# Expert 0 of the MoE moved wholly into the drain rounds of the attention pipeline, with a second PSUM bank for its early down projections

A Trainium2 kernel in raw Bass, reviewed for correctness before it was run.

## The reference

~~~python
import numpy as np
import jax
import jax.numpy as jnp
def _softmax(x, axis=-1):
    return jax.nn.softmax(x, axis=axis)
def _gelu(x):
    return jax.nn.gelu(x, approximate=True)
def _silu(x):
    return jax.nn.silu(x)
def _sigmoid(x):
    return jax.nn.sigmoid(x)
def _layernorm(x, axis=-1, eps=1e-05):
    m = jnp.mean(x, axis=axis, keepdims=True)
    v = jnp.var(x, axis=axis, keepdims=True)
    return (x - m) / jnp.sqrt(v + eps)
def _scatter_add(tgt, idx, src, axis=0):
    return tgt.at[idx].add(src)
def _segment_sum(src, seg, n):
    return jax.ops.segment_sum(src, seg, n)
kernel_name = 'mk_vit_tower_d1_tok_img768_r4_cf57db'
def setup_inputs(seed: int=0):
    np.random.seed(seed)
    _w = jnp.asarray
    def _rec_inputs():
        import jax
        import jax.numpy as jnp
        _rk = jax.random.key(seed)
        x = -0.00016672 + 0.999947 * jax.random.normal(jax.random.fold_in(_rk, 1), (32, 96, 96, 3), jnp.float32)
        return x
    x = _rec_inputs()
    def _L0_tok_setup():
        import jax, jax.numpy as jnp
        import numpy as np
        P = 16
        def _extract_patches(images, p):
            B, H, W, C = images.shape
            gh, gw = (H // p, W // p)
            x = images.reshape(B, gh, p, gw, p, C)
            x = x.transpose(0, 1, 3, 2, 4, 5)
            return x.reshape(B, gh * gw, p * p * C)
        key = jax.random.key(seed)
        k1, k2, k3 = jax.random.split(key, 3)
        B, H, Wd, C = (64, 96, 96, 3)
        dims = 192
        patch_dim = P * P * C
        num_patches = H // P * (Wd // P)
        images = jax.random.normal(k1, (B, H, Wd, C), dtype=jnp.float32)
        W = jax.random.normal(k2, (patch_dim, dims), dtype=jnp.float32) * patch_dim ** (-0.5)
        b = jnp.zeros((dims,), dtype=jnp.float32)
        emb_table = jax.random.normal(k3, (num_patches + 2, dims), dtype=jnp.float32) * 0.02
        return {'images': images, 'W': W, 'b': b, 'emb_table': emb_table}
    _L0_tok_all = _L0_tok_setup()
    _L0_tok_in = {k: v for k, v in _L0_tok_all.items() if k in ('W', 'b', 'emb_table')}
    del _L0_tok_all
    def _L0_attn_setup():
        import jax, jax.numpy as jnp
        import numpy as np
        NUM_HEADS = 12
        NUM_LANDMARKS = 64
        PINV_ITERS = 6
        def moore_penrose_iter_pinv(x, iters=PINV_ITERS):
            abs_x = jnp.abs(x)
            col = abs_x.sum(axis=-1)
            row = abs_x.sum(axis=-2)
            z = jnp.swapaxes(x, -1, -2) / (jnp.max(col) * jnp.max(row))
            I = jnp.eye(x.shape[-1], dtype=x.dtype)
            for _ in range(iters):
                xz = x @ z
                z = 0.25 * z @ (13.0 * I - xz @ (15.0 * I - xz @ (7.0 * I - xz)))
            return z
        def _reference_tuple_inner(x, w_qkv, w_proj, b_proj):
            B, N, C = x.shape
            H = NUM_HEADS
            m = NUM_LANDMARKS
            d = C // H
            scale = d ** (-0.5)
            original_N = N
            rem = N % m
            if rem > 0:
                x = jnp.pad(x, ((0, 0), (m - rem, 0), (0, 0)))
                N = x.shape[1]
            qkv = x @ w_qkv.T
            q, k, v = jnp.split(qkv, 3, axis=-1)
            to_heads = lambda t: t.reshape(B, N, H, d).transpose(0, 2, 1, 3)
            q, k, v = (to_heads(q), to_heads(k), to_heads(v))
            q = q * scale
            l = N // m
            q_landmarks = q.reshape(B, H, m, l, d).mean(axis=3)
            k_landmarks = k.reshape(B, H, m, l, d).mean(axis=3)
            sim1 = jnp.einsum('bhnd,bhmd->bhnm', q, k_landmarks)
            sim2 = jnp.einsum('bhid,bhjd->bhij', q_landmarks, k_landmarks)
            sim3 = jnp.einsum('bhmd,bhnd->bhmn', q_landmarks, k)
            attn1 = jax.nn.softmax(sim1, axis=-1)
            attn2 = jax.nn.softmax(sim2, axis=-1)
            attn3 = jax.nn.softmax(sim3, axis=-1)
            attn2_inv = moore_penrose_iter_pinv(attn2, PINV_ITERS)
            attn = attn1 @ attn2_inv @ attn3
            out = attn1 @ (attn2_inv @ (attn3 @ v))
            out = out.transpose(0, 2, 1, 3).reshape(B, N, C)
            out = out[:, -original_N:]
            out = out @ w_proj.T + b_proj
            return (out, attn)
        key = jax.random.key(seed)
        k1, k2, k3, k4 = jax.random.split(key, 4)
        B, N, C = (2, 512, 192)
        x = jax.random.normal(k1, (B, N, C), dtype=jnp.float32)
        w_qkv = jax.random.normal(k2, (3 * C, C), dtype=jnp.float32) * 0.02
        w_proj = jax.random.normal(k3, (C, C), dtype=jnp.float32) * 0.02
        b_proj = jax.random.normal(k4, (C,), dtype=jnp.float32) * 0.02
        return {'x': x, 'w_qkv': w_qkv, 'w_proj': w_proj, 'b_proj': b_proj}
    _L0_attn_all = _L0_attn_setup()
    _L0_attn_in = {k: v for k, v in _L0_attn_all.items() if k in ('w_qkv', 'w_proj', 'b_proj')}
    del _L0_attn_all
    def _L0_ffn_setup():
        import jax, jax.numpy as jnp
        import numpy as np
        EPS = 1e-05
        def _ln(x, g, b):
            m = jnp.mean(x, axis=-1, keepdims=True)
            v = jnp.mean((x - m) ** 2, axis=-1, keepdims=True)
            return (x - m) / jnp.sqrt(v + EPS) * g + b
        key = jax.random.key(seed)
        ks = jax.random.split(key, 16)
        B, S, D, H, E, K = (32, 128, 192, 12, 8, 2)
        Dff = 4 * D
        s = 0.02
        return {'x': jax.random.normal(ks[0], (B, S, D), dtype=jnp.float32), 'ln1_g': jnp.ones((D,), jnp.float32), 'ln1_b': jnp.zeros((D,), jnp.float32), 'in_proj_w': jax.random.normal(ks[1], (3 * D, D), jnp.float32) * s, 'in_proj_b': jnp.zeros((3 * D,), jnp.float32), 'out_proj_w': jax.random.normal(ks[2], (D, D), jnp.float32) * s, 'out_proj_b': jnp.zeros((D,), jnp.float32), 'ln2_g': jnp.ones((D,), jnp.float32), 'ln2_b': jnp.zeros((D,), jnp.float32), 'router_w': jax.random.normal(ks[3], (E, D), jnp.float32) * s, 'router_b': jnp.zeros((E,), jnp.float32), 'w1': jax.random.normal(ks[4], (E, D, Dff), jnp.float32) * s, 'b1': jnp.zeros((E, Dff), jnp.float32), 'w2': jax.random.normal(ks[5], (E, Dff, D), jnp.float32) * s, 'b2': jnp.zeros((E, D), jnp.float32)}
    _L0_ffn_all = _L0_ffn_setup()
    _L0_ffn_in = {k: v for k, v in _L0_ffn_all.items() if k in ('ln1_g', 'ln1_b', 'in_proj_w', 'in_proj_b', 'out_proj_w', 'out_proj_b', 'ln2_g', 'ln2_b', 'router_w', 'router_b', 'w1', 'b1', 'w2', 'b2')}
    del _L0_ffn_all
    return {'x': x, 'L0_tok_W': _L0_tok_in['W'], 'L0_tok_b': _L0_tok_in['b'], 'L0_tok_emb_table': _L0_tok_in['emb_table'], 'L0_attn_w_qkv': _L0_attn_in['w_qkv'], 'L0_attn_w_proj': _L0_attn_in['w_proj'], 'L0_attn_b_proj': _L0_attn_in['b_proj'], 'L0_ffn_ln1_g': _L0_ffn_in['ln1_g'], 'L0_ffn_ln1_b': _L0_ffn_in['ln1_b'], 'L0_ffn_in_proj_w': _L0_ffn_in['in_proj_w'], 'L0_ffn_in_proj_b': _L0_ffn_in['in_proj_b'], 'L0_ffn_out_proj_w': _L0_ffn_in['out_proj_w'], 'L0_ffn_out_proj_b': _L0_ffn_in['out_proj_b'], 'L0_ffn_ln2_g': _L0_ffn_in['ln2_g'], 'L0_ffn_ln2_b': _L0_ffn_in['ln2_b'], 'L0_ffn_router_w': _L0_ffn_in['router_w'], 'L0_ffn_router_b': _L0_ffn_in['router_b'], 'L0_ffn_w1': _L0_ffn_in['w1'], 'L0_ffn_b1': _L0_ffn_in['b1'], 'L0_ffn_w2': _L0_ffn_in['w2'], 'L0_ffn_b2': _L0_ffn_in['b2']}
def reference(x, L0_tok_W, L0_tok_b, L0_tok_emb_table, L0_attn_w_qkv, L0_attn_w_proj, L0_attn_b_proj, L0_ffn_ln1_g, L0_ffn_ln1_b, L0_ffn_in_proj_w, L0_ffn_in_proj_b, L0_ffn_out_proj_w, L0_ffn_out_proj_b, L0_ffn_ln2_g, L0_ffn_ln2_b, L0_ffn_router_w, L0_ffn_router_b, L0_ffn_w1, L0_ffn_b1, L0_ffn_w2, L0_ffn_b2):
    import jax
    import jax.numpy as jnp
    def _L0_tok_ref(images, W, b, emb_table):
        import jax, jax.numpy as jnp
        import numpy as np
        P = 16
        def _extract_patches(images, p):
            B, H, W, C = images.shape
            gh, gw = (H // p, W // p)
            x = images.reshape(B, gh, p, gw, p, C)
            x = x.transpose(0, 1, 3, 2, 4, 5)
            return x.reshape(B, gh * gw, p * p * C)
        patches = _extract_patches(images, P)
        x = jnp.einsum('bnd,de->bne', patches, W) + b
        cls = jnp.zeros_like(x[:, :1, :])
        x = jnp.concatenate([cls, x], axis=1)
        n_tok = x.shape[1]
        pos = emb_table[:n_tok]
        return x + pos[None]
    def _L0_attn_ref(x, w_qkv, w_proj, b_proj):
        import jax, jax.numpy as jnp
        import numpy as np
        NUM_HEADS = 12
        NUM_LANDMARKS = 64
        PINV_ITERS = 6
        def moore_penrose_iter_pinv(x, iters=PINV_ITERS):
            abs_x = jnp.abs(x)
            col = abs_x.sum(axis=-1)
            row = abs_x.sum(axis=-2)
            z = jnp.swapaxes(x, -1, -2) / (jnp.max(col) * jnp.max(row))
            I = jnp.eye(x.shape[-1], dtype=x.dtype)
            for _ in range(iters):
                xz = x @ z
                z = 0.25 * z @ (13.0 * I - xz @ (15.0 * I - xz @ (7.0 * I - xz)))
            return z
        def _reference_tuple_inner(x, w_qkv, w_proj, b_proj):
            B, N, C = x.shape
            H = NUM_HEADS
            m = NUM_LANDMARKS
            d = C // H
            scale = d ** (-0.5)
            original_N = N
            rem = N % m
            if rem > 0:
                x = jnp.pad(x, ((0, 0), (m - rem, 0), (0, 0)))
                N = x.shape[1]
            qkv = x @ w_qkv.T
            q, k, v = jnp.split(qkv, 3, axis=-1)
            to_heads = lambda t: t.reshape(B, N, H, d).transpose(0, 2, 1, 3)
            q, k, v = (to_heads(q), to_heads(k), to_heads(v))
            q = q * scale
            l = N // m
            q_landmarks = q.reshape(B, H, m, l, d).mean(axis=3)
            k_landmarks = k.reshape(B, H, m, l, d).mean(axis=3)
            sim1 = jnp.einsum('bhnd,bhmd->bhnm', q, k_landmarks)
            sim2 = jnp.einsum('bhid,bhjd->bhij', q_landmarks, k_landmarks)
            sim3 = jnp.einsum('bhmd,bhnd->bhmn', q_landmarks, k)
            attn1 = jax.nn.softmax(sim1, axis=-1)
            attn2 = jax.nn.softmax(sim2, axis=-1)
            attn3 = jax.nn.softmax(sim3, axis=-1)
            attn2_inv = moore_penrose_iter_pinv(attn2, PINV_ITERS)
            attn = attn1 @ attn2_inv @ attn3
            out = attn1 @ (attn2_inv @ (attn3 @ v))
            out = out.transpose(0, 2, 1, 3).reshape(B, N, C)
            out = out[:, -original_N:]
            out = out @ w_proj.T + b_proj
            return (out, attn)
        return _reference_tuple_inner(x, w_qkv, w_proj, b_proj)[0]
    def _L0_ffn_ref(x, ln1_g, ln1_b, in_proj_w, in_proj_b, out_proj_w, out_proj_b, ln2_g, ln2_b, router_w, router_b, w1, b1, w2, b2):
        import jax, jax.numpy as jnp
        import numpy as np
        EPS = 1e-05
        def _ln(x, g, b):
            m = jnp.mean(x, axis=-1, keepdims=True)
            v = jnp.mean((x - m) ** 2, axis=-1, keepdims=True)
            return (x - m) / jnp.sqrt(v + EPS) * g + b
        B, S, D = x.shape
        H = 12
        Dh = D // H
        E = router_w.shape[0]
        K = 2
        x2 = _ln(x, ln1_g, ln1_b)
        qkv = x2 @ in_proj_w.T + in_proj_b
        q, k, v = jnp.split(qkv, 3, axis=-1)
        q = q.reshape(B, S, H, Dh)
        k = k.reshape(B, S, H, Dh)
        v = v.reshape(B, S, H, Dh)
        scores = jnp.einsum('bqhd,bkhd->bhqk', q, k) / jnp.sqrt(jnp.float32(Dh))
        attn = jax.nn.softmax(scores, axis=-1)
        ao = jnp.einsum('bhqk,bkhd->bqhd', attn, v).reshape(B, S, D)
        ao = ao @ out_proj_w.T + out_proj_b
        x = x + ao
        xm = _ln(x, ln2_g, ln2_b).reshape(B * S, D)
        T = B * S
        logits = xm @ router_w.T + router_b
        probs = jax.nn.softmax(logits, axis=-1)
        topw, topi = jax.lax.top_k(probs, K)
        topw = topw / jnp.sum(topw, axis=-1, keepdims=True)
        combine = jnp.zeros((T, E), xm.dtype).at[jnp.arange(T)[:, None], topi].add(topw)
        out = jnp.zeros_like(xm)
        for e in range(E):
            h = jax.nn.gelu(xm @ w1[e] + b1[e], approximate=False)
            y = h @ w2[e] + b2[e]
            out = out + combine[:, e:e + 1] * y
        x = x + out.reshape(B, S, D)
        return x
    h = _L0_tok_ref(x, L0_tok_W, L0_tok_b, L0_tok_emb_table)
    h = h + _L0_attn_ref(_layernorm(h, axis=-1), L0_attn_w_qkv, L0_attn_w_proj, L0_attn_b_proj)
    h = h + _L0_ffn_ref(_layernorm(h, axis=-1), L0_ffn_ln1_g, L0_ffn_ln1_b, L0_ffn_in_proj_w, L0_ffn_in_proj_b, L0_ffn_out_proj_w, L0_ffn_out_proj_b, L0_ffn_ln2_g, L0_ffn_ln2_b, L0_ffn_router_w, L0_ffn_router_b, L0_ffn_w1, L0_ffn_b1, L0_ffn_w2, L0_ffn_b2)
    return h
_drawn_inputs = setup_inputs
def setup_inputs(seed=0):
    import zlib
    import numpy as np
    out = dict(_drawn_inputs(seed))
    spreads = {'L0_tok_b': (0.0, 0.1),
     'L0_ffn_ln1_g': (1.0, 0.6),
     'L0_ffn_ln1_b': (0.0, 0.8),
     'L0_ffn_in_proj_b': (0.0, 0.491),
     'L0_ffn_out_proj_b': (0.0, 0.1),
     'L0_ffn_ln2_g': (1.0, 0.6),
     'L0_ffn_ln2_b': (0.0, 0.683),
     'L0_ffn_router_b': (0.0, 0.338),
     'L0_ffn_b1': (0.0, 0.723),
     'L0_ffn_b2': (0.0, 0.327)}
    factors = {'L0_ffn_in_proj_w': 5.293, 'L0_ffn_out_proj_w': 3.159}
    for name, (base, spread) in spreads.items():
        noise = np.random.default_rng([zlib.crc32(name.encode()), seed]).standard_normal(out[name].shape)
        drawn = base * np.exp(spread * noise) if base else spread * noise
        out[name] = jnp.asarray(drawn.astype(out[name].dtype))
    for name, factor in factors.items():
        out[name] = (out[name] * factor).astype(out[name].dtype)
    return out
~~~

## The kernel before

This version passed the check below.

Parts that the change does not touch are left out, as marked.

~~~python
from contextlib import ExitStack
import numpy as np
import concourse.bass as bass
from concourse import mybir
F32 = mybir.dt.float32
F32R = mybir.dt.float32r
ALU = mybir.AluOpType
ACT = mybir.ActivationFunctionType
AX = mybir.AxisListType
IMAGES, GRID, PATCH, D = 32, 6, 16, 192
TOK = GRID * GRID + 1
PADS = 64 - TOK
S = TOK + 1
NB = 3
R = NB * S
T = -(-IMAGES // NB)
FIRST_IMAGE = [min(NB * t, IMAGES - NB) for t in range(T)]
PD = PATCH * PATCH * 3
PC = PD // 128
H, DH = 12, 16
HC, CH = 4, 3
KB = D - 128
ONES = KB
AUG = KB + 7
GROUPS = T * H
ITERS = 6
SLOTS = 2 * ITERS
E, DFF = 8, 768
FC = DFF // 128
EPS = 1e-5
MASK = -(2.0 ** 40)
ROOT = float(np.float32(np.sqrt(PADS)))
C_ID, C_IDW, C_NEG, C_W, C_WINV, C_HALF = 0, 128, 243, 357, 358, 359
C_COLS = 360
def build(nc, patches, pos, consts, aug1, aug2, w_tok, b_tok, row_mask, wqk1, wv1, wproj1, wqk2, wv2,
          wproj2, router, w1, b1, w2, b2, affine, out):
    with ExitStack() as ctx:
        early = ExitStack()
        first = ExitStack()
        def sb(name, shape, dtype=F32, stack=ctx):
            return stack.enter_context(nc.sbuf_tensor(name, shape, dtype))
        def psum(name, shape):
            return ctx.enter_context(nc.psum_tensor(name, shape, F32))
        def sem(name):
            return ctx.enter_context(nc.semaphore(name))
        def sems(name, n):
            return [sem(f"{name}{i}") for i in range(n)]
        cst = sb("cst", [128, C_COLS])
        ident = cst[:, C_ID:C_ID + 128]
# ... lines 50 to 55 left out
        wv_2 = [sb(f"wv1{k}", [128, D]) for k in range(2)]
        wtok = sb("wtok", [128, PC, D], stack=first)
        btok = sb("btok", [1, D], stack=first)
        rmask = sb("rmask", [1, R], stack=first)
        post = sb("post", [R, D], stack=first)
        pt = sb("pt", [128, PC * R], stack=first)
        wqk = [[sb(f"wqk0{k}", [128, 2, CH * 128], stack=first) for k in range(2)], wqk_2]
        wv = [[sb(f"wv0{k}", [128, D], stack=first) for k in range(2)], wv_2]
        first.close()
        XF = [sb(f"xf_{s}", [R, HC, R]) for s in range(CH)]
        xm_hi = sb("xm_hi", [128, T * R], F32R)
# ... lines 67 to 73 left out
        aff = sb("aff", [128, 8])
        b1t = sb("b1t", [128, E, FC])
        nrm = sb("nrm", [R, D])
        stats = sb("stats", [R, 6])
# ... lines 78 to 120 left out
        xm_end = sb("xm_end", [128, T * R], F32R)
        hf = [sb(f"hf{k}", [128, NB * R]) for k in range(2)]
        w1t = [[sb(f"w1t{p}{k}", [128, DFF]) for k in range(2)] for p in range(2)]
        w2t = [sb(f"w2t{p}", [128, FC, D]) for p in range(2)]
        gall = sb("gall", [R, GROUPS, R], stack=early)
        X = [sb(f"x_{s}", [R, HC, R], stack=early) for s in range(CH)]
        P = [sb(f"p_{s}", [R, HC, R], stack=early) for s in range(CH)]
        Y = [sb(f"y_{s}", [R, HC, R], stack=early) for s in range(CH)]
        W = [sb(f"w_{s}", [R, HC, R], stack=early) for s in range(CH)]
        early.close()
        w1_hi = [[sb(f"w1_hi{p}{k}", [128, DFF], F32R) for k in range(2)] for p in range(2)]
        w1_lo = [[sb(f"w1_lo{p}{k}", [(128, KB)[k], DFF], F32R) for k in range(2)] for p in range(2)]
        w2_hl = [sb(f"w2_hl{p}", [128, FC, 2 * D], F32R) for p in range(2)]
        h_hi = [sb(f"h_hi{k}", [128, FC, NB * R], F32R) for k in range(2)]
        h_lo = [sb(f"h_lo{k}", [128, FC, NB * R], F32R) for k in range(2)]
        bank = [psum(f"bank{i}", [128, 512]) for i in range(8)]
        scp, btp, gp, avp, f0, f1 = bank[0:3], bank[3], bank[4], bank[5], bank[6], bank[7]
        inv_bank, f = bank[0:3], bank[3:8]
        h_bank, y_bank = [*bank[0:3], f1], [*bank[3:6], f0]
        consts_in = sem("consts_in")
        weights_in = sem("weights_in")
# ... lines 142 to 164 left out
        b_xp, b_acc, b_var, b_rstd, b_pool, b_step = sem("b_xp"), sem("b_acc"), sem("b_var"), sem("b_rstd"), sem("b_pool"), sem("b_step")
        b_norm, b_xmt_ps, b_xmt_sb, b_xmall = sem("b_norm"), sem("b_xmt_ps"), sem("b_xmt_sb"), sem("b_xmall")
        b_router_ps, b_lg, b_lsh, b_pe8 = sem("b_router_ps"), sem("b_lg"), sem("b_lsh"), sem("b_pe8")
        c_step = sem("c_step")
# ... lines 169 to 176 left out
        y_ps = sems("y_ps", 2)
        y_used = sems("y_used", 4)
        BLOCKS = [(0, 3), (3, 3), (6, 3), (9, 2)]
        Y_USES = [len([j for j in range(T) if j % 4 == b]) for b in range(4)]
        Y_TILES = [[j for k in (b, b + 2) for j in range(BLOCKS[k][0], sum(BLOCKS[k]))] for b in range(2)]
        W1_SPLITS, W2_SPLITS, XM_SPLITS = 4, 2, 4
        started = sem("started")
        primed = [prt_sb, av_sb, v_sb, k_sb, *sub_done, *exp_done, *g_ps, *x_done, *half_ps,
                  low_done, *gelu_done, *y_ps, *y_used]
        def at(semaphore, count):
            count = count + 1 if any(semaphore is x for x in primed) else count
            return max(count, 0) if isinstance(count, int) else count
        def gate(eng):
            eng.nop(nofuse=True)
        block = ctx.enter_context(nc.Block())
        def heads(b, n, m=HC):
            return b[0:R, 0:m * n].rearrange("p (j n) -> p j n", n=n)
        def rounds(eng, one):
            for g in range(3):
                one(g, True, g >= 1, g >= 2, False)
            with eng.Fori(3, T - 1) as g:
                one(g, True, True, True, True)
            one(T - 1, True, True, True, True)
            for g in range(T, T + 3):
                one(g, False, g < T + 1, g < T + 2, True)
        def passes(eng, one):
            one(-2, False, False, True)
            one(-1, False, True, True)
            with eng.Fori(0, T - 2) as t:
                one(t, True, True, True)
            one(T - 2, True, True, False)
            one(T - 1, True, False, False)
        EARLY_BLOCKS = 3
        EARLY_TILES = sum(BLOCKS[EARLY_BLOCKS - 1])
        EARLY_CHUNKS = EARLY_BLOCKS * FC
        hid = [("hidden", n) for n in range(EARLY_CHUNKS)]
        dwn = [("down", n) for n in range(EARLY_TILES)]
        early_units = {}
        def place_units(units, g, k0, k1):
            for n, unit in enumerate(units):
                early_units.setdefault((g, k0 + n * (k1 - k0) // len(units)), []).append(unit)
        place_units(hid[0:2 * FC], T, 0, 8)
        place_units(dwn[0:3], T, 8, SLOTS)
        place_units(hid[2 * FC:], T + 1, 1, 7)
        place_units(dwn[3:6], T + 1, 7, 10)
        place_units(dwn[6:8], T + 1, 10, SLOTS)
        place_units(dwn[8:], T + 2, 1, 2)
        def experts(eng, expert):
            expert(0, 0, 0, (3,))
            with eng.Fori(0, E // 2 - 1) as i:
                expert(2 * i + 1, 1, i, (0, 1, 2, 3))
                expert(2 * i + 2, 0, i + 1, (0, 1, 2, 3))
            expert(E - 1, 1, E // 2 - 1, (0, 1, 2, 3))
        def block_order(blocks, hidden, down):
            for n, blk in enumerate(blocks):
                hidden(blk)
                if n:
                    down(blocks[n - 1])
            down(blocks[-1])
        class Chain:
            def __init__(self, eng, sem_):
                self.eng, self.sem, self.base, self.n = eng, sem_, 0, 0
            def done(self, ins):
                self.n += 1
                ins.then_inc(self.sem, 1)
            def wait(self):
                self.eng.wait_ge(self.sem, at(self.sem, self.base + self.n))
        @block.sync
        def _(sp):
            sp.dma_start(pt[:, :], patches[:, 0, :]).then_inc(patches_in, 16)
            sp.dma_start(wtok[:, :, :], w_tok).then_inc(consts_in, 16)
            sp.dma_start(cst[:, :], consts).then_inc(consts_in, 16)
            sp.dma_start(btok[:, :], b_tok).then_inc(consts_in, 16)
            sp.dma_start(rmask[:, :], row_mask).then_inc(consts_in, 16)
            sp.dma_start(post[:, :], pos).then_inc(consts_in, 16)
            sp.dma_start(xtb1[KB:AUG, :], aug1).then_inc(consts_in, 16)
            sp.dma_start(xtb2[KB:AUG, :], aug2).then_inc(consts_in, 16)
            for k, (lo, hi) in enumerate([(0, 128), (128, 128 + AUG)]):
                sp.dma_start(wqk[0][k][0:hi - lo, :, :], wqk1[lo:hi, :, :]).then_inc(consts_in, 16)
            for k, (lo, hi) in enumerate([(0, 128), (128, D)]):
                sp.dma_start(wv[0][k][0:hi - lo, :], wv1[lo:hi, :]).then_inc(consts_in, 16)
            with sp.Fori(1, T) as t:
                sp.wait_ge(lin_ps, at(lin_ps, t))
                sp.dma_start(pt[:, :], patches[:, t, :]).then_inc(patches_in, 16)
            for k, (lo, hi) in enumerate([(0, 128), (128, 128 + AUG)]):
                sp.dma_start(wqk[1][k][0:hi - lo, :, :], wqk2[lo:hi, :, :]).then_inc(weights_in, 16)
            for k, (lo, hi) in enumerate([(0, 128), (128, D + 1)]):
                for dst, src in ((wv[1], wv2), (wo[0], wproj1), (wo[1], wproj2), (wr, router)):
                    sp.dma_start(dst[k][0:hi - lo, :], src[lo:hi, :]).then_inc(weights_in, 16)
# ... lines 266 to 268 left out
            def load_expert(e, p):
                sp.dma_start(w1t[p][0][:, :], w1[e, 0:128, :]).then_inc(expert_in[p], 16)
                for half in range(2):
                    sp.dma_start(w1t[p][1][half * KB:(half + 1) * KB, :], w1[e, 128:D, :]).then_inc(expert_in[p], 16)
                sp.dma_start(w2t[p][:, :, :], w2[e, :, :].rearrange("p (c d) -> p c d", c=FC)).then_inc(expert_in[p], 16)
            for p in range(2):
                load_expert(p, p)
# ... lines 276 to 282 left out
            for b in range(4):
                sp.wait_ge(y_used[b], at(y_used[b], E * Y_USES[b]))
            for b in range(NB):
                src = hall[b * S:b * S + TOK, 0:T - 1, :]
                dst = out[0:NB * (T - 1), :, :].rearrange("(t b) i d -> b i t d", b=NB)[b]
                sp.dma_start(dst, src).then_inc(out_done, 16)
            for b in range(NB * T - IMAGES, NB):
                sp.dma_start(out[FIRST_IMAGE[-1] + b, :, :], hall[b * S:b * S + TOK, T - 1, :]).then_inc(out_done, 16)
            sp.wait_ge(out_done, at(out_done, 16 * (NB + NB - (NB * T - IMAGES))))
        CONSTS_IN = 16 * 11
        WEIGHTS_IN = 16 * 13
        FIXED = 6
        @block.tensor
        def _(pe):
            mm = nc.tensor.matmul
            def tr(dst, src, n):
                return nc.tensor.transpose(dst, src, ident[0:n, 0:n])
            def to_features(src, b):
                tr(b[:, 0:R], src[:, 0:128], R)
                return tr(b[0:KB, R:2 * R], src[:, 128:D], R)
            def queries_or_keys(q, l, xb, dst):
                w = wqk[l]
                for c in range(CH):
                    mm(dst[:, c * R:(c + 1) * R], w[0][:, q, c * 128:(c + 1) * 128], xta[:, :], start=True, stop=False)
                    last = mm(dst[:, c * R:(c + 1) * R], w[1][0:AUG, q, c * 128:(c + 1) * 128], xb[0:AUG, :],
                              start=False, stop=True)
                return last
            def linear(src, w, k, dst, n=D):
                mm(dst[0:R, 0:n], src[0][:, :], w[0][:, :], start=True, stop=False)
                return mm(dst[0:R, 0:n], src[1][0:k, :], w[1][0:k, :], start=False, stop=True)
            def scores(c, dst):
                return mm(dst[0:R, 0:HC * R], qt[:, c * R:(c + 1) * R], ktm[:, c, :, :].rearrange("p j n -> p (j n)"),
                          start=True, stop=True)
            pe.wait_ge(consts_in, at(consts_in, CONSTS_IN))
# ... lines 317 to 385 left out
            def half_step(g, k):
                n = k // 2
                for s in range(CH):
                    if k % 2 == 0:
                        pe.wait_ge(x_done[s], at(x_done[s], 7 * g + n + 1))
                        left, right = X[s], X[s]
                    else:
                        pe.wait_ge(p_done[s], at(p_done[s], ITERS * g + n + 1))
                        pe.wait_ge(w_done[s], at(w_done[s], ITERS * g + n + 1))
# ... lines 395 to 473 left out
            def stage_c(t, k):
                if k == 1:
                    pe.wait_ge(c_cmb, at(c_cmb, t + 1))
                    pe.wait_ge(a_sub, at(a_sub, min(CH * (t + 1) + 2, CH * T) if isinstance(t, int) else CH * (t + 1) + 2))
                    tr(f[4][0:E, 0:R], cmb[:, :], R).then_inc(c_cmbt_ps, 1)
                if k == 2:
                    pe.wait_ge(c_cmbt_sb, at(c_cmbt_sb, t + 1))
                    mm(f[4][0:R, 0:D], cmbt[:, :], b2t[:, :], start=True, stop=True).then_inc(c_b2_ps, 1)
            def one(g, inverse, a, b, c):
                for k in range(SLOTS):
                    if inverse:
                        half_step(g, k)
                    if a:
                        stage_a(g - 1, k)
                    if b:
                        stage_b(g - 2, k)
                    if c:
                        stage_c(g - 3, k)
                    for unit in early_units.get((g, k), []) if not inverse else []:
                        early(*unit)
            def hidden_chunk(e, p, i, b):
                blk, f = i // FC, i % FC
                t0, nt = BLOCKS[blk]
                cols = slice(t0 * R, (t0 + nt) * R)
                dst = b[:, 0:nt * R]
                w = slice(f * 128, (f + 1) * 128)
                mm(dst, w1_lo[p][1][:, w], xm_end[0:KB, cols], start=True, stop=False)
                mm(dst, w1_lo[p][0][:, w], xm_hi[:, cols], start=False, stop=False)
                mm(dst, w1_hi[p][0][:, w], xm_lo[:, cols], start=False, stop=False)
                mm(dst, w1_hi[p][1][:, w], xm_end[:, cols], start=False, stop=False)
                mm(dst, w1_hi[p][0][:, w], xm_hi[:, cols], start=False, stop=True).then_inc(h_ps, 1)
            def down_tile(e, p, t, b):
                blk = min(t // NB, len(BLOCKS) - 1)
                t0 = BLOCKS[blk][0]
                rows = slice((t - t0) * R, (t - t0 + 1) * R)
                for f in range(FC):
                    if t == t0:
                        pe.wait_ge(low_done, at(low_done, e * FC * 4 + blk * FC + f + 1))
                    mm(b[0:R, 0:2 * D], h_hi[blk % 2][:, f, rows], w2_hl[p][:, f, :], start=(f == 0), stop=False)
                    last = mm(b[0:R, 0:D], h_lo[blk % 2][:, f, rows], w2_hl[p][:, f, 0:D], start=False, stop=(f == FC - 1))
                last.then_inc(y_ps[blk % 2], 1)
            def early(kind, n):
                if kind == "hidden":
                    if n == 0:
                        pe.wait_ge(b_xmall, at(b_xmall, XM_SPLITS * EARLY_TILES))
                        pe.wait_ge(w1_split[0], at(w1_split[0], W1_SPLITS))
                    if n >= 2:
                        pe.wait_ge(gelu_done[(n - 2) % 4], at(gelu_done[(n - 2) % 4], (n - 2) // 4 + 1))
                    hidden_chunk(0, 0, n, bank[n % 2])
                else:
                    if n == 0:
                        pe.wait_ge(w2_split[0], at(w2_split[0], W2_SPLITS))
                    if n >= 1:
                        pe.wait_ge(y_used[(n - 1) % 4], at(y_used[(n - 1) % 4], (n - 1) // 4 + 1))
                    down_tile(0, 0, n, bank[2])
            rounds(pe, one)
            pe.wait_ge(b_xmall, at(b_xmall, XM_SPLITS * T))
            pe.wait_ge(c_b2, at(c_b2, T))
            for n in range(EARLY_CHUNKS - 2, EARLY_CHUNKS):
                pe.wait_ge(gelu_done[n % 4], at(gelu_done[n % 4], n // 4 + 1))
            pe.wait_ge(y_used[(EARLY_TILES - 1) % 4], at(y_used[(EARLY_TILES - 1) % 4], (EARLY_TILES - 1) // 4 + 1))
            def expert(e, p, n, blocks):
                def hidden(blk):
                    for i in range(blk * FC, (blk + 1) * FC):
                        pe.wait_ge(gelu_done[i % 4], at(gelu_done[i % 4], e * FC + i // 4))
                        hidden_chunk(e, p, i, h_bank[i % 4])
                def down(blk):
                    if blk == blocks[0]:
                        pe.wait_ge(w2_split[p], at(w2_split[p], W2_SPLITS * (n + 1)))
                    for t in range(BLOCKS[blk][0], sum(BLOCKS[blk])):
                        pe.wait_ge(y_used[t % 4], at(y_used[t % 4], e * Y_USES[t % 4] + t // 4))
                        down_tile(e, p, t, y_bank[t % 4])
                pe.wait_ge(w1_split[p], at(w1_split[p], W1_SPLITS * (n + 1)))
                block_order(blocks, hidden, down)
            experts(pe, expert)
        @block.scalar
        def _(act):
            def copy(dst, src):
                return nc.scalar.activation(dst, src, ACT.Copy)
            def affine_out(dst, src, k, which):
                n = 128 if k == 0 else KB
                c = 4 * k + 2 * which
                return nc.scalar.activation(dst, src, ACT.Identity, bias=aff[0:n, c + 1:c + 2], scale=aff[0:n, c:c + 1])
            def keys_out(src, done):
                for j in range(0, 2):
                    q = slice(32 * j, 32 * j + 32)
                    copy(ktm[q, :, j, :], src[q, 0:CH * R].rearrange("p (c n) -> p c n", n=R)).then_inc(done, 1)
            def by_head(ap):
                return ap.rearrange("p (h d) -> p h d", d=DH)
            def xt_out(t):
                act.wait_ge(xt_ps, at(xt_ps, t + 1))
                copy(xta[:, :], f1[:, 0:R]).then_inc(xt_sb, 1)
                copy(xtb1[0:KB, :], f1[0:KB, R:2 * R]).then_inc(xt_sb, 1)
            def qk_out(t):
                act.wait_ge(k_ps, at(k_ps, t + 1))
                act.wait_ge(fixed, at(fixed, FIXED))
                keys_out(scp[1], k_sb)
                act.wait_ge(q_ps, at(q_ps, t + 1))
                copy(qt[:, :], scp[2][:, 0:CH * R]).then_inc(q_sb, 1)
            def v_out(t):
                act.wait_ge(v_ps, at(v_ps, t + 1))
                act.wait_ge(g_ps[2], at(g_ps[2], t))
                copy(prt[:, :, :, R:R + DH].rearrange("p c j d -> p (c j) d"), by_head(f0[0:R, 0:D])).then_inc(v_sb, 1)
# ... lines 577 to 585 left out
            def gram_out(t, c):
                act.wait_ge(g_ps[c], at(g_ps[c], t + 1))
                gate(act)
                for i, b in enumerate((gp, avp)):
                    src = heads(b, R + DH + 1, 2)
                    copy(gall[:, bass.ds(t * H + (c * HC + 2 * i), 2), :], src[:, :, 0:R])
# ... lines 592 to 622 left out
            def half_step(g, k):
                n = k // 2
                for s in range(CH):
                    if k % 2 == 0:
                        act.wait_ge(half_ps[s], at(half_ps[s], SLOTS * g + k + 1))
                        copy(P[s][:, :, :], heads(inv_bank[s], R)).then_inc(p_done[s], 1)
                    elif n < ITERS - 1:
# ... lines 630 to 663 left out
            def stage_b(t, k):
# ... lines 665 to 669 left out
                if k == 9:
                    act.wait_ge(b_xmt_ps, at(b_xmt_ps, t + 1))
                    act.wait_ge(b_xmall, at(b_xmall, XM_SPLITS * t))
                    affine_out2(xmt, f[1], b_xmt_sb, 1)
            def stage_c(t, k):
# ... lines 675 to 680 left out
            def one(g, inverse, a, b, c):
                if inverse:
                    for s in range(CH):
                        x74(s, 7 * g + 1)
                for k in range(SLOTS):
                    if inverse:
                        half_step(g, k)
                    if a:
                        stage_a(g - 1, k)
                    if b:
                        stage_b(g - 2, k)
                    if c:
                        stage_c(g - 3, k)
                    for unit in early_units.get((g, k), []) if not inverse else []:
                        early(*unit)
            def gelu_chunk(e, i, b):
                blk, f = i // FC, i % FC
                n = BLOCKS[blk][1] * R
                act.wait_ge(h_ps, at(h_ps, e * FC * 4 + i + 1))
                if f == 0:
                    act.wait_ge(y_ps[blk % 2], at(y_ps[blk % 2], e * len(Y_TILES[blk % 2]) + (3 if blk > 1 else 0)))
                gate(act)
                nc.scalar.activation(h_hi[blk % 2][:, f, 0:n], b[:, 0:n], ACT.Gelu,
                                     bias=b1t[:, e, f:f + 1]).then_inc(high_done, 1)
                act.wait_ge(low_done, at(low_done, e * FC * 4 + max(i - 1, 0)))
                gate(act)
                nc.scalar.activation(hf[i % 2][:, 0:n], b[:, 0:n], ACT.Gelu,
                                     bias=b1t[:, e, f:f + 1]).then_inc(gelu_done[i % 4], 1)
            def early(kind, n):
                if kind == "hidden":
                    gelu_chunk(0, n, bank[n % 2])
            rounds(act, one)
            def expert(e, p, n, blocks):
                for i in range(blocks[0] * FC, (blocks[-1] + 1) * FC):
                    gelu_chunk(e, i, h_bank[i % 4])
            experts(act, expert)
        @block.vector
        def _(dve):
            V = nc.vector
            def norm_stats(ch, st, m, src, var_sem):
                ch.wait()
                gate(dve)
                ch.done(V.bn_stats(st[:, :], src))
                ch.wait()
                gate(dve)
                V.bn_aggr(m[:, :], st[:, :]).then_inc(var_sem, 1)
            def wide(ap):
                return ap.unsqueeze(2).to_broadcast([R, HC, R])
            def shift(ch, c, src, done):
                ch.done(V.tensor_reduce(mx[:, c, :], heads(src, R), axis=AX.X, op=ALU.max))
                ch.wait()
                V.tensor_tensor(sd[:, c], heads(src, R), wide(mx[:, c, :]), ALU.subtract).then_inc(done, 1)
            def keys_out(src, done):
                for j in range(2, HC):
                    q = slice(32 * j, 32 * j + 32)
                    V.tensor_copy(ktm[q, :, j, :], src[q, 0:CH * R].rearrange("p (c n) -> p c n", n=R)).then_inc(done, 1)
            dve.wait_ge(consts_in, at(consts_in, CONSTS_IN))
            V.memset(ktm[:, :, :, :], 0.0).then_inc(fixed, 1)
            V.tensor_copy(prt[:, :, :, R + DH].rearrange("p c j -> p (c j)"), wcol.to_broadcast([R, H])).then_inc(fixed, 1)
            V.memset(v1[:, :, DH:DH + 1], 1.0).then_inc(fixed, 1)
            V.memset(aot[1][KB:KB + 1, :], 1.0).then_inc(fixed, 1)
            V.memset(xmt[1][KB:KB + 1, :], 1.0).then_inc(fixed, 1)
            V.memset(lg[:, E:2 * E], -3.0e38).then_inc(fixed, 1)
# ... lines 744 to 777 left out
            PER_PASS = 2 + CH * (1 + 6)
            BEFORE = {-2: 0}
            def one(t, tile, middle, front):
                c1.base, c1.n = BEFORE[t] if isinstance(t, int) else BEFORE[0] + t * PER_PASS, 0
                if front:
                    front1_a(t + 2)
# ... lines 784 to 796 left out
                if isinstance(t, int):
                    BEFORE[t + 1] = c1.base + c1.n
                else:
                    assert c1.n == PER_PASS
                    BEFORE[T - 2] = BEFORE[0] + (T - 2) * PER_PASS
# ... lines 802 to 817 left out
            def half_step(g, k):
                n = k // 2
                for s in range(CH):
                    if k % 2 == 0:
                        dve.wait_ge(p_done[s], at(p_done[s], ITERS * g + n + 1))
                        dve.wait_ge(y_done[s], at(y_done[s], ITERS * g + n + 1))
                        V.scalar_tensor_tensor(W[s][:, :, :], P[s][:, :, :], -0.25, Y[s][:, :, :], ALU.mult, ALU.add)\
                            .then_inc(w_done[s], 1)
                    else:
                        dve.wait_ge(half_ps[s], at(half_ps[s], SLOTS * g + k + 1))
                        new = XF[s] if k == SLOTS - 1 else X[s]
                        V.scalar_tensor_tensor(new[:, :, :], X[s][:, :, :], 3.25, heads(inv_bank[s], R), ALU.mult, ALU.add)\
                            .then_inc(x_done[s], 1)
                        if k == SLOTS - 1 and not (isinstance(g, int) and g == T - 1):
                            first_x(g + 1, s)
            def shift2(t, c, src):
# ... lines 834 to 908 left out
            A_STEPS, B_STEPS, BEST_STEPS = 1 + 1 + 1 + 1 + CH, CH + 1 + 5, 5
            def one(g, inverse, a, b, c):
# ... lines 911 to 915 left out
                cb.base, cb.n = (g - 2) * B_STEPS, 0
                for k in range(SLOTS):
                    if inverse:
                        half_step(g, k)
                    if a:
                        stage_a(g - 1, k)
                    if b:
                        stage_b(g - 2, k)
                    if c:
                        stage_c(g - 3, k)
                    for unit in early_units.get((g, k), []) if not inverse else []:
                        early(*unit)
                assert not a or ca.n == A_STEPS
                assert not b or cb.n == B_STEPS - BEST_STEPS
            def low_chunk(e, i):
                blk, f = i // FC, i % FC
                n = BLOCKS[blk][1] * R
                dve.wait_ge(gelu_done[i % 4], at(gelu_done[i % 4], e * FC + i // 4 + 1))
                V.tensor_tensor(h_lo[blk % 2][:, f, 0:n], hf[i % 2][:, 0:n], h_hi[blk % 2][:, f, 0:n], ALU.subtract)\
                    .then_inc(low_done, 1)
            def add_tile(e, j, bk):
                b = 0 if j in Y_TILES[0] else 1
                dve.wait_ge(y_ps[b], at(y_ps[b], e * len(Y_TILES[b]) + Y_TILES[b].index(j) + 1))
                V.scalar_tensor_tensor(hall[:, j, :], bk[0:R, D:2 * D], comball[:, j, bass.ds(e, 1)],
                                       hall[:, j, :], ALU.mult, ALU.add).then_inc(acc_low, 1)
                dve.wait_ge(acc_low, at(acc_low, e * T + j + 1))
                V.scalar_tensor_tensor(hall[:, j, :], bk[0:R, 0:D], comball[:, j, bass.ds(e, 1)],
                                       hall[:, j, :], ALU.mult, ALU.add).then_inc(y_used[j % 4], 1)
            def early(kind, n):
                if kind == "hidden":
                    low_chunk(0, n)
                else:
                    dve.wait_ge(c_b2, at(c_b2, n + 1))
                    add_tile(0, n, bank[2])
            for s in range(CH):
                first_x(0, s)
            rounds(dve, one)
            dve.wait_ge(c_b2, at(c_b2, T))
            def expert(e, p, n, blocks):
                def hidden(blk):
                    for i in range(blk * FC, (blk + 1) * FC):
                        low_chunk(e, i)
                def down(blk):
                    if blk == 0:
                        for b in range(4):
                            dve.wait_ge(y_used[b], at(y_used[b], e * Y_USES[b]))
                    for j in range(BLOCKS[blk][0], sum(BLOCKS[blk])):
                        add_tile(e, j, y_bank[j % 4])
                block_order(blocks, hidden, down)
            experts(dve, expert)
        @block.gpsimd
        def _(pool):
            G = nc.gpsimd
            for x in primed:
                pool.sem_inc(x, 1)
            pool.sem_inc(started, 1)
            pool.wait_ge(consts_in, at(consts_in, CONSTS_IN))
            def inv_sqrt(var_sem, m, ve, rs, count, step, done):
                pool.wait_ge(var_sem, at(var_sem, count))
                gate(pool)
                G.tensor_scalar(ve[:, :], m[:, 1:2], EPS, None, ALU.add).then_inc(step, 1)
                pool.wait_ge(step, at(step, count))
                G.tensor_tensor(rs[:, :], ve[:, :], half, ALU.pow).then_inc(done, 1)
            with pool.Fori(0, T) as t:
                inv_sqrt(var_done, mv, veps, rstd, t + 1, pool_step, rstd_done)
            pool.wait_ge(red_done, at(red_done, 1))
            G.partition_all_reduce(redall[:, :], red[:, :], R, bass.bass_isa.ReduceOp.max).then_inc(redall_done, 1)
            eye = neg_eye.unsqueeze(1).to_broadcast([R, HC, R])
            def finish_y(g, n):
                for s in range(CH):
                    pool.wait_ge(x74_done[s], at(x74_done[s], ITERS * g + n + 1))
                    G.tensor_tensor(Y[s][:, :, :], Y[s][:, :, :], eye, ALU.add).then_inc(y_done[s], 1)
            def stage_a(t, k):
                if k in (2, 3):
                    inv_sqrt(a_var, mv, veps, rstd, 2 * t + k - 1, a_pool, a_rstd)
            def stage_b(t, k):
                if k == 6:
                    inv_sqrt(b_var, mv2, veps2, rstd2, t + 1, b_pool, b_rstd)
                    pool.wait_ge(b_xp, at(b_xp, t + 1))
                    G.tensor_tensor(hall[:, t, :], hall[:, t, :], xps[:, :], ALU.add).then_inc(b_acc, 1)
                if k == 10:
                    pool.wait_ge(b_xmt_sb, at(b_xmt_sb, 2 * (t + 1)))
                    cols = bass.ds(t * R, R)
                    gate(pool)
                    G.tensor_copy(xm_hi[:, cols], xmt[0][:, :]).then_inc(b_xmall, 1)
                    G.tensor_copy(xm_end[0:KB, cols], xmt[1][0:KB, :]).then_inc(b_xmall, 1)
                    pool.wait_ge(b_xmall, at(b_xmall, XM_SPLITS * t + 2))
                    G.tensor_tensor(xm_lo[:, cols], xmt[0][:, :], xm_hi[:, cols], ALU.subtract).then_inc(b_xmall, 1)
                    pool.wait_ge(b_xmall, at(b_xmall, XM_SPLITS * t + 3))
                    G.tensor_tensor(xm_end[KB:2 * KB, cols], xmt[1][0:KB, :], xm_end[0:KB, cols], ALU.subtract).then_inc(b_xmall, 1)
                    pool.wait_ge(b_xmall, at(b_xmall, XM_SPLITS * t + 4))
            def split(p, dst, src, done, count):
                if len(src) == 1:
                    G.tensor_copy(dst, src[0]).then_inc(done[p], 1)
                else:
                    pool.wait_ge(done[p], at(done[p], count))
                    gate(pool)
                    G.tensor_tensor(dst, src[0], src[1], ALU.subtract).then_inc(done[p], 1)
            def split_step(i, p, n):
# ... lines 1015 to 1023 left out
                elif n == 4:
                    split(p, high2, [w2t[p][:, :, :]], w2_split, None)
                else:
                    split(p, low2, [w2t[p][:, :, :], high2], w2_split, W2_SPLITS * i + 1)
            def one(g, inverse, a, b, c):
                if inverse:
                    finish_y(g, 0)
                for k in range(SLOTS):
                    if inverse and k % 2 == 1 and k < SLOTS - 1:
                        finish_y(g, k // 2 + 1)
                    if a:
# ... lines 1035 to 1045 left out
            with pool.Fori(1, E // 2) as i:
                for p in range(2):
                    for b in range(2):
                        pool.wait_ge(y_ps[b], at(y_ps[b], (2 * i + p - 1) * len(Y_TILES[b])))
                    for n in range(6):
                        split_step(i, p, n)
def kernel(**inputs):
# ... lines 1053 to 1056 left out
    x = a["x"].reshape(IMAGES, GRID, PATCH, GRID, PATCH, 3).transpose(0, 1, 3, 2, 4, 5).reshape(IMAGES, GRID * GRID, PD)
    rows = np.zeros((T, NB, S, PD), f)
    for t in range(T):
        rows[t, :, 1:TOK] = x[FIRST_IMAGE[t]:FIRST_IMAGE[t] + NB]
    patches = rows.reshape(T, R, PC, 128).transpose(3, 0, 2, 1).reshape(128, T, PC * R)
    pos = np.zeros((NB, S, D), f)
    pos[:, 0:TOK] = a["L0_tok_emb_table"][0:TOK]
    w_tok = a["L0_tok_W"].reshape(PC, 128, D).transpose(1, 0, 2)
    consts = np.zeros((128, C_COLS), f)
    consts[:, C_ID:C_ID + 128] = np.eye(128, dtype=f)
    row_mask = np.zeros((1, NB, S), f)
    row_mask[:, :, 1:TOK] = 1
    aug = np.zeros((2, 7, NB, S), f)
    aug[:, 0] = 1
    consts[0:R, C_IDW:C_IDW + R] = np.eye(R, dtype=f)
    consts[0:R, C_NEG:C_NEG + R] = -3.75 * np.eye(R, dtype=f)
    for b in range(NB):
        aug[:, 1 + b, b] = 1
        aug[:, 4 + b] = MASK
# ... lines 1076 to 1082 left out
    def qk_layout(w, bias):
        o = np.zeros((128 + AUG, 2, H, 32), f)
        for q in range(2):
            o[0:D, q, :, 0:DH] = w[q * D:(q + 1) * D].T.reshape(D, H, DH)
            if bias is not None:
                o[D, q, :, 0:DH] = bias[q * D:(q + 1) * D].reshape(H, DH)
            for b in range(NB):
                o[D + 1 + NB * q + b, q, :, DH + b] = 1
        return o.reshape(128 + AUG, 2, H * 32)
    def with_bias(w, bias):
        o = np.zeros((w.shape[1] + 1, w.shape[0]), f)
        o[:-1] = w.T
        o[-1] = bias
        return o
    wq, wi = a["L0_attn_w_qkv"], a["L0_ffn_in_proj_w"]
    bi = a["L0_ffn_in_proj_b"]
    affine = np.zeros((128, 8), f)
    for n, name in enumerate(("ln1_g", "ln1_b", "ln2_g", "ln2_b")):
        v = a["L0_ffn_" + name]
        affine[:, n] = v[0:128]
        affine[0:KB, 4 + n] = v[128:D]
    arrays = {
# ... lines 1105 to 1110 left out
        "router": with_bias(a["L0_ffn_router_w"], a["L0_ffn_router_b"]),
        "w1": a["L0_ffn_w1"], "b1": a["L0_ffn_b1"].reshape(E, FC, 128).transpose(2, 0, 1),
        "w2": a["L0_ffn_w2"].reshape(E, FC, 128, D).transpose(0, 2, 1, 3).reshape(E, 128, FC * D),
        "b2": a["L0_ffn_b2"], "affine": affine,
    }
    arrays = {k: np.ascontiguousarray(v) for k, v in arrays.items()}
    nc = bacc.Bacc("TRN2", target_bir_lowering=False, num_devices=1)
    aps = {k: nc.dram_tensor(k, v.shape, F32, kind="ExternalInput").ap() for k, v in arrays.items()}
    out = nc.dram_tensor("out", (IMAGES, TOK, D), F32, kind="ExternalOutput").ap()
    build(nc, out=out, **aps)
    r = run_bass_kernel_spmd(nc, [arrays], core_ids=[0])
    return r.results[0]["out"]
~~~

## The change

The change runs all four blocks of expert 0, instead of three, while the last attention and router stages drain, so the expert loop starts at expert 1. Each early hidden block waits only for the token tiles it reads. From tile 4 on, the down projections alternate between `bank[2]` and `bank[5]`, so that PE can fill one bank while DVE adds the other. With every expert in the loop running all four blocks, the `blocks` argument and the hand-over waits for a partly finished expert go away.

~~~diff
--- before.py
+++ after.py
@@ -205,35 +205,32 @@
             with eng.Fori(0, T - 2) as t:
                 one(t, True, True, True)
             one(T - 2, True, True, False)
             one(T - 1, True, False, False)
-        EARLY_BLOCKS = 3
-        EARLY_TILES = sum(BLOCKS[EARLY_BLOCKS - 1])
-        EARLY_CHUNKS = EARLY_BLOCKS * FC
-        hid = [("hidden", n) for n in range(EARLY_CHUNKS)]
-        dwn = [("down", n) for n in range(EARLY_TILES)]
         early_units = {}
-        def place_units(units, g, k0, k1):
-            for n, unit in enumerate(units):
-                early_units.setdefault((g, k0 + n * (k1 - k0) // len(units)), []).append(unit)
-        place_units(hid[0:2 * FC], T, 0, 8)
-        place_units(dwn[0:3], T, 8, SLOTS)
-        place_units(hid[2 * FC:], T + 1, 1, 7)
-        place_units(dwn[3:6], T + 1, 7, 10)
-        place_units(dwn[6:8], T + 1, 10, SLOTS)
-        place_units(dwn[8:], T + 2, 1, 2)
+        def place_units(kind, first, end, g, k0, k1):
+            for n in range(first, end):
+                early_units.setdefault((g, k0 + (n - first) * (k1 - k0) // (end - first)), []).append((kind, n))
+        place_units("hidden", 0, 12, T, 0, 8)
+        place_units("down", 0, 3, T, 8, 12)
+        place_units("hidden", 12, 18, T + 1, 1, 7)
+        place_units("down", 3, 8, T + 1, 7, 12)
+        place_units("down", 8, 9, T + 2, 0, 1)
+        place_units("hidden", 18, 24, T + 2, 0, 3)
+        place_units("down", 9, 11, T + 2, 3, 4)
+        def early_y_bank(t):
+            return bank[2] if t < NB or t % 2 else bank[5]
         def experts(eng, expert):
-            expert(0, 0, 0, (3,))
             with eng.Fori(0, E // 2 - 1) as i:
-                expert(2 * i + 1, 1, i, (0, 1, 2, 3))
-                expert(2 * i + 2, 0, i + 1, (0, 1, 2, 3))
-            expert(E - 1, 1, E // 2 - 1, (0, 1, 2, 3))
-        def block_order(blocks, hidden, down):
-            for n, blk in enumerate(blocks):
+                expert(2 * i + 1, 1, i)
+                expert(2 * i + 2, 0, i + 1)
+            expert(E - 1, 1, E // 2 - 1)
+        def block_order(hidden, down):
+            for blk in range(len(BLOCKS)):
                 hidden(blk)
-                if n:
-                    down(blocks[n - 1])
-            down(blocks[-1])
+                if blk:
+                    down(blk - 1)
+            down(len(BLOCKS) - 1)
         class Chain:
             def __init__(self, eng, sem_):
                 self.eng, self.sem, self.base, self.n = eng, sem_, 0, 0
             def done(self, ins):
@@ -513,39 +510,39 @@
                     last = mm(b[0:R, 0:D], h_lo[blk % 2][:, f, rows], w2_hl[p][:, f, 0:D], start=False, stop=(f == FC - 1))
                 last.then_inc(y_ps[blk % 2], 1)
             def early(kind, n):
                 if kind == "hidden":
+                    if n % FC == 0:
+                        pe.wait_ge(b_xmall, at(b_xmall, XM_SPLITS * sum(BLOCKS[n // FC])))
                     if n == 0:
-                        pe.wait_ge(b_xmall, at(b_xmall, XM_SPLITS * EARLY_TILES))
                         pe.wait_ge(w1_split[0], at(w1_split[0], W1_SPLITS))
                     if n >= 2:
                         pe.wait_ge(gelu_done[(n - 2) % 4], at(gelu_done[(n - 2) % 4], (n - 2) // 4 + 1))
                     hidden_chunk(0, 0, n, bank[n % 2])
                 else:
                     if n == 0:
                         pe.wait_ge(w2_split[0], at(w2_split[0], W2_SPLITS))
-                    if n >= 1:
-                        pe.wait_ge(y_used[(n - 1) % 4], at(y_used[(n - 1) % 4], (n - 1) // 4 + 1))
-                    down_tile(0, 0, n, bank[2])
+                    before = n - (1 if n <= NB else 2)
+                    if before >= 0:
+                        pe.wait_ge(y_used[before % 4], at(y_used[before % 4], before // 4 + 1))
+                    down_tile(0, 0, n, early_y_bank(n))
             rounds(pe, one)
-            pe.wait_ge(b_xmall, at(b_xmall, XM_SPLITS * T))
             pe.wait_ge(c_b2, at(c_b2, T))
-            for n in range(EARLY_CHUNKS - 2, EARLY_CHUNKS):
+            for n in range(4 * FC - 2, 4 * FC):
                 pe.wait_ge(gelu_done[n % 4], at(gelu_done[n % 4], n // 4 + 1))
-            pe.wait_ge(y_used[(EARLY_TILES - 1) % 4], at(y_used[(EARLY_TILES - 1) % 4], (EARLY_TILES - 1) // 4 + 1))
-            def expert(e, p, n, blocks):
+            def expert(e, p, n):
                 def hidden(blk):
                     for i in range(blk * FC, (blk + 1) * FC):
                         pe.wait_ge(gelu_done[i % 4], at(gelu_done[i % 4], e * FC + i // 4))
                         hidden_chunk(e, p, i, h_bank[i % 4])
                 def down(blk):
-                    if blk == blocks[0]:
+                    if blk == 0:
                         pe.wait_ge(w2_split[p], at(w2_split[p], W2_SPLITS * (n + 1)))
                     for t in range(BLOCKS[blk][0], sum(BLOCKS[blk])):
                         pe.wait_ge(y_used[t % 4], at(y_used[t % 4], e * Y_USES[t % 4] + t // 4))
                         down_tile(e, p, t, y_bank[t % 4])
                 pe.wait_ge(w1_split[p], at(w1_split[p], W1_SPLITS * (n + 1)))
-                block_order(blocks, hidden, down)
+                block_order(hidden, down)
             experts(pe, expert)
         @block.scalar
         def _(act):
             def copy(dst, src):
@@ -709,10 +706,10 @@
             def early(kind, n):
                 if kind == "hidden":
                     gelu_chunk(0, n, bank[n % 2])
             rounds(act, one)
-            def expert(e, p, n, blocks):
-                for i in range(blocks[0] * FC, (blocks[-1] + 1) * FC):
+            def expert(e, p, n):
+                for i in range(4 * FC):
                     gelu_chunk(e, i, h_bank[i % 4])
             experts(act, expert)
         @block.vector
         def _(dve):
@@ -945,14 +942,14 @@
                 if kind == "hidden":
                     low_chunk(0, n)
                 else:
                     dve.wait_ge(c_b2, at(c_b2, n + 1))
-                    add_tile(0, n, bank[2])
+                    add_tile(0, n, early_y_bank(n))
             for s in range(CH):
                 first_x(0, s)
             rounds(dve, one)
             dve.wait_ge(c_b2, at(c_b2, T))
-            def expert(e, p, n, blocks):
+            def expert(e, p, n):
                 def hidden(blk):
                     for i in range(blk * FC, (blk + 1) * FC):
                         low_chunk(e, i)
                 def down(blk):
@@ -960,9 +957,9 @@
                         for b in range(4):
                             dve.wait_ge(y_used[b], at(y_used[b], e * Y_USES[b]))
                     for j in range(BLOCKS[blk][0], sum(BLOCKS[blk])):
                         add_tile(e, j, y_bank[j % 4])
-                block_order(blocks, hidden, down)
+                block_order(hidden, down)
             experts(dve, expert)
         @block.gpsimd
         def _(pool):
             G = nc.gpsimd
~~~

## The check

The check is the build for the chip, then a run in the instruction-level simulator with its race detector on. The run must end, and the outputs must be finite and agree with the reference within bounds. The ways it can end:

A. it passes
B. a data race: two accesses to the same memory (SBUF, PSUM or DRAM) that nothing orders, a PSUM bank conflict among them
C. a semaphore race: a wait that different increments can meet, or an increment or clear that is not ordered with a wait and can change what the wait sees
D. deadlock or hang: instructions wait on each other for ever, whether the build finds the cycle, the simulator stops, or the run times out
E. NaN or inf turns up in an output or on the way
F. wrong values: finite, but they differ from the reference by more than the check allows
G. a read of memory that was never written or still holds another tile's data, or an access out of bounds
H. the build refuses the kernel: no space, an operand or instruction that the hardware rules do not allow, or a check of the builder such as low-precision accumulation
I. the chip stops the program with an error

## The review, before the run

T = 11, FC = 6 and SLOTS = 12. Round 11 holds hidden 0–11 and down 0–2. Round 12 holds hidden 12–17 and down 3–7. Round 13 holds down 8, hidden 18–23 and down 9–10.

**Early waits checked**
- Inputs: `XM_SPLITS * sum(BLOCKS[n // FC])` gives 12, 24, 36 and 44. The last is reached in round 12 by Pool's `stage_b(10, 10)`, before hidden 18.
- Hidden banks: chunk n waits for `gelu_done` of n−2, the last user of `bank[n % 2]`. Chunk 18 needs count 5 on semaphore 0, which chunks 0, 4, 8, 12 and 16 supply, plus the priming.
- `h_hi` and `h_lo`: chunk 18 waits for `y_ps[1]` ≥ 3 (tiles 3, 4, 5), issued in round 12. `hf` is guarded by `low_done`.
- Down banks: tiles 0–3 use bank 2, tiles 5, 7, 9 use bank 2, and tiles 4, 6, 8, 10 use bank 5. `before` is 0, 1, 2, 2, 3, 4, 5, 6, 7, 8 for n = 1..10. Each reuse among early tiles is covered.
- `add_tile` order is 0..10, so `acc_low` and the `Y_TILES` indices match. Totals of `y_ps` and `y_used` per expert are unchanged, so Pool's later weight splits still count correctly.

**Doubtful but probably sound**
- DVE's `add_tile(0, 10)` waits for `c_b2` ≥ 11 at slot 3 of round 13. PE makes that product at slot 2. If DVE's own add in `stage_c` came after slot 3, this would deadlock; that code is not shown. Slot 3 looks chosen for it, since stages precede early units within a slot.
- `bank[5]` is `f[2]`. Down 4 takes it at slot 8 of round 12, when `stage_b(10)` still runs. Its use there is not shown; the visible transpose evacuation uses `f[1]`, and `stage_c` uses only `f[4]`.

**Hand-over to expert 1: the least trusted place**

The old code ended the rounds with a PE wait on `y_used[(EARLY_TILES - 1) % 4]`, which released `bank[2]` after its last early tile. That wait is deleted. `h_bank` is `[*bank[0:3], f1]`, so `h_bank[2]` is `bank[2]`.

The last early user of `bank[2]` is now tile 9. DVE reads it twice in `add_tile(0, 9, early_y_bank(9))` and then signals `y_used[1]`, count 3.

After issuing down 9, PE proceeds as follows:
- Down 10 has `before` = 8, so it waits for `y_used[0]` ≥ 3, which is tile 8, not 9.
- `c_b2` ≥ 11 must precede DVE's `add_tile(0, 10)`, and no stage work lies between adds 9 and 10. It cannot stand for the completion of add 9.
- `gelu_done` for chunks 22 and 23 comes from ACT. Those gelus depend on `low_done` up to 22, which DVE produces before add 9.
- `w1_split[1]` is Pool's weight work and is unrelated.
- Expert 1, i = 2, waits for `gelu_done[2]` ≥ 1·6 + 0, which is chunk 22 again. Then `hidden_chunk(1, 1, 2, bank[2])` writes 128 partitions × 342 columns.

DVE reads 114 partitions × 384 columns of that bank. No semaphore path leads from those reads to the write. PE waits for `y_used[1]` ≥ 3 only at expert 1's down tile 1, after the hidden block.

`bank[5]` is fine: expert 1's tile 2 waits for `y_used[2]` ≥ 3, which includes tile 10. Bank 7 is covered by `c_b2`.

Down 10 and two hidden chunks lie between, so timing probably keeps the data right, but that is not an order. The Trainium skill's PSUM page says engines must be kept apart by semaphore per bank and quadrant. A detector that follows semaphore order should report this.

Numerics, shapes and initialisation are unchanged.

Chances: A 8%, B 80%, C 2%, D 6%, E 0%, F 2%, G 1%, H 1%, I 0%.

Forecast: B

## The result

The version failed with a data race.

~~~text
PsumBankConflict: PSUM bank conflict (core 0): PE WRITE(bank2) and the earlier DVE READ(bank2) both use PSUM bank 2, partitions 0-31, and nothing orders them: the earlier instruction is DVE instruction #1265 and engine PE is only synchronized with DVE instructions through #1263. Two engines may not access one 2048-byte PSUM bank within the same 32-partition quadrant at the same time, reads included and whether or not their bytes overlap (here partitions 0-113 on DVE and 0-127 on PE): the bank is one single-ported RAM per partition and the hardware does not arbitrate. On trn2 the NEFF runs to completion and NRT reports TRAINIUM_NC_ERROR_TYPE_PSUM_COLLISION (NRT_EXEC_COMPLETED_WITH_ERR, code 1004), a colliding read can return corrupted data and a colliding Activation or DVE write is mostly dropped; measured for every pairing of a PE write, an Activation read or write and a DVE read or write in one block, clean across quadrants and across banks. Order the two with a semaphore wait, or put them on different banks. (neuron-cc's scheduler fences such pairs, in a pass concourse does not run; Tile serializes the accesses to each PSUM bank.)
Prior Instruction I-6600 : DVE TensorScalarPtr wait:S[acc_low]>=10 out=[dt.float32@hall_set+1728:[[2112, 114], [1, 192]]] in=[dt.float32@bank2_set:[[512, 114], [1, 192]], dt.float32@comball_set+72:[[88, 114], [1, 1]], dt.float32@hall_set+1728:[[2112, 114], [1, 192]]] op0=AluOpType.mult reverse0=False op1=AluOpType.add reverse1=False apply_transpose=False is_tensor_scalar_addr=False is_scalar_tensor_tensor=True is_tensor_tensor_scan=False negate_second_output=False  update:S[y_used1]++1
Current Instruction I-2415 :  PE Matmult wait:S[gelu_done2]>=R[PE_tmp_2400] out=[dt.float32@bank2_set:[[512, 128], [1, 342]]] in=[dt.float32r@xm_end_set:[[1254, 64], [1, 342]], dt.float32r@w1_lo11_set+256:[[768, 64], [1, 128]]] start_tensor_calc=True stop_tensor_calc=False tile_size=(64, 128) tile_position=(0, 0) 
~~~

## The repair

A later version passed the same check. Against the failing version:

~~~diff
--- before.py
+++ after.py
@@ -523,18 +523,20 @@
                         pe.wait_ge(w2_split[0], at(w2_split[0], W2_SPLITS))
                     before = n - (1 if n <= NB else 2)
                     if before >= 0:
                         pe.wait_ge(y_used[before % 4], at(y_used[before % 4], before // 4 + 1))
                     down_tile(0, 0, n, early_y_bank(n))
             rounds(pe, one)
             pe.wait_ge(c_b2, at(c_b2, T))
             for n in range(4 * FC - 2, 4 * FC):
                 pe.wait_ge(gelu_done[n % 4], at(gelu_done[n % 4], n // 4 + 1))
+            for t in range(T - 2, T):
+                pe.wait_ge(y_used[t % 4], at(y_used[t % 4], t // 4 + 1))
             def expert(e, p, n):
                 def hidden(blk):
                     for i in range(blk * FC, (blk + 1) * FC):
                         pe.wait_ge(gelu_done[i % 4], at(gelu_done[i % 4], e * FC + i // 4))
                         hidden_chunk(e, p, i, h_bank[i % 4])
                 def down(blk):
                     if blk == 0:
                         pe.wait_ge(w2_split[p], at(w2_split[p], W2_SPLITS * (n + 1)))
                     for t in range(BLOCKS[blk][0], sum(BLOCKS[blk])):
~~~

## Why

**The two instructions.** The DVE side writes `hall_set+1728`, and 1728 = 9 · 192, so j = 9. It reads `comball_set+72`, and 72 = 9 · 8, so e = 0. It waits for `acc_low` ≥ 10 = 0 · 11 + 9 + 1 and updates `y_used1`. This is the second `scalar_tensor_tensor` of `add_tile(0, 9, early_y_bank(9))`. Tile 9 is odd and not below `NB`, so `early_y_bank` gives `bank[2]`.

The PE side reads `w1_lo11_set+256`, so p = 1, k = 1 and f = 2. It reads `xm_end_set` without an offset, so block 0. It writes 342 = 3 · 114 columns of bank 2. This is the first matmul of `hidden_chunk(e, p, 2, h_bank[2])`, and `h_bank[2]` is `bank[2]`. The wait count sits in a register, so the instruction is in the `Fori`. It is the first trip, e = 1, because on later trips PE has already passed expert 1's `y_used` waits.

**Why nothing orders them.** The old code closed the rounds with a wait on `y_used[(EARLY_TILES - 1) % 4]`. That was tile 8, then the last early tile in `bank[2]`. The change deletes the wait while it moves the last early use of `bank[2]` to tile 9. PE's remaining ties to DVE all stop short of add 9:

- Down 9 waits at its first tile for `low_done` up to 3 · 6 + 6 = 24, which is `low_chunk(0, 23)`. DVE runs that chunk in slot 2 of round 13, before add 9 in slot 3.
- Down 10 has `before = n - (1 if n <= NB else 2)` = 8, so it waits for tile 8 (`y_used[0]` ≥ 3).
- `gelu_done` of chunks 22 and 23 comes from ACT. Chunk 2 of expert 1 waits for `gelu_done[2]` ≥ 1 · 6 + 0, which is chunk 22 again.
- The wait on `c_b2` ≥ 11 did not cover add 9, as the message shows; the lines that raise `c_b2` are left out.

The first later wait on `y_used[1]` ≥ 3 (tiles 1, 5, 9) is at tile 1 of expert 1's `down(0)`. `block_order` runs that after `hidden(0)` and `hidden(1)`, so chunk 2 writes `bank[2]` before it. Chunks 6 and 10 come before that wait too, but they are ordered behind add 9: chunk 6 waits for `gelu_done[2]` ≥ 7, the second gelu of expert 1's chunk 2, which waits for `low_done` ≥ 25, and that is `low_chunk(1, 0)`, run by DVE after add 9.

The tool reports PE as synchronised through #1263, with the conflicting read at #1265. That fits `low_chunk(0, 23)` followed by the two halves of add 9; it would also fit a DVE instruction of `stage_c` in slot 3, whose lines are left out. The numbering is not printed in full, so which line is #1263 is not settled.

**The repair.** It adds
`for t in range(T - 2, T): pe.wait_ge(y_used[t % 4], at(y_used[t % 4], t // 4 + 1))`
after the rounds. For t = 9 this waits for `y_used[1]` ≥ 3, before the priming that `at` adds. That increment is attached to the very DVE instruction named in the message. PE therefore cannot start any chunk of expert 1 until the last early read of `bank[2]` has completed. This is a true order, so it cures the fault and does not only silence the check.

For t = 10 the wait releases `bank[5]`. By the code that bank was already protected: expert 1's tile 2, the first to use `y_bank[2]`, waits for `y_used[2]` ≥ 3 (tiles 2, 6, 10). That half is not needed for the reported conflict. A loop over t = 9 alone would be the smallest form (not run).

**What stays open.** The simulator stopped at this conflict. PE had by then issued its early writes of `bank[5]` and passed its wait on `c_b2` ≥ 11 with no report; what would have come afterwards was not judged by the failing run. The later version passed with those lines as they were.

## On a chip

It could do harm: the Trainium skill's page "PSUM — Partial Sum Buffer" says that a TensorE write and a VectorE read overlapping in one bank and quadrant raise `PSUM_COLLISION` (status 1004) and that the colliding read mostly gets wrong data. If the write landed before the read, by the code, tile 9's product in columns 0–341 would be replaced by hidden values. Whether the two would meet in time on a chip is not shown, since down 10 and two hidden chunks lie between down 9 and that write in PE's order.

## The review in hindsight

The review named the letter, the bank, both instructions and the missing wait. The deciding step was to ask who last uses `bank[2]` in the early part and then follow every wait PE passes up to `hidden_chunk(1, 1, 2, bank[2])`. It also saw that the wait of down 10 covers "tile 8, not 9".

One gap leaves the verdict unchanged. The list of PE's ties to DVE starts after down 9 is issued, and its nearest `low_done` is "up to 22". It passes over down 9's own `pe.wait_ge(low_done, ...)`, which reaches 24 and is the closest tie to add 9 in the lines shown. An argument that no path exists had to close that one too.

The review places the next `y_used[1]` wait "after the hidden block". That is right; more exactly, `block_order` runs both `hidden(0)` and `hidden(1)` before `down(0)`. Chunks 6 and 10 in those blocks are ordered behind add 9 through `gelu_done` and `low_done`, so chunk 2 is the one write of `bank[2]` left open.

## What to carry to other kernels

When a change moves the last use of a PSUM bank to a later tile or another engine step, recompute which wait releases that bank to its next user, above all where a prologue hands over to a main loop with a different bank map. If a hand-over wait is deleted, look for another wait that covers the completion of the new last reader, and add one if there is none. A reuse distance of two tiles inside the prologue leaves the last two tiles uncovered by those waits at its end: check for each that a later wait covers it before its bank is written. Work queued in between gives time, but no order.
